# A change to a kernel

A Trainium2 kernel in raw Bass. Each change is traced through the code before it is run; then its result is given, and at the end why.

## The inputs

The reference program's inputs, by name, type and shape:

~~~text
x: float32 [4, 512, 512]
ctx_1024: float32 [4, 512, 256]
L0_xattn_in_proj_w: float32 [512, 256]
L0_xattn_conv_w: float32 [512, 1, 4]
L0_xattn_conv_b: float32 [512]
L0_xattn_x_proj_w: float32 [48, 512]
L0_xattn_dt_proj_w: float32 [512, 16]
L0_xattn_dt_proj_b: float32 [512]
L0_xattn_A_log: float32 [512, 16]
L0_xattn_D: float32 [512]
L0_ffn_gate_w: float32 [16, 512]
L0_ffn_sgate_w: float32 [1, 512]
L0_ffn_w13: float32 [16, 704, 512]
L0_ffn_w2: float32 [16, 512, 352]
L0_ffn_shared_gate_up_w: float32 [2816, 512]
L0_ffn_shared_down_w: float32 [512, 1408]
L1_xattn_in_proj_w: float32 [512, 256]
L1_xattn_conv_w: float32 [512, 4]
L1_xattn_conv_b: float32 [512]
L1_xattn_x_proj_w: float32 [48, 512]
L1_xattn_dt_proj_w: float32 [512, 16]
L1_xattn_dt_proj_b: float32 [512]
L1_xattn_A_log: float32 [512, 16]
L1_xattn_D: float32 [512]
L1_ffn_w_gate: float32 [2048, 512]
L1_ffn_w_up: float32 [2048, 512]
L1_ffn_w_down: float32 [512, 2048]
~~~

## The kernel

This version passes the check below. Parts that the changes do not touch are left out, as marked.

~~~python
import concourse.bass as bass
from concourse import mybir
from contextlib import ExitStack
F32 = mybir.dt.float32
F16 = mybir.dt.float16
BF16 = mybir.dt.bfloat16
I32 = mybir.dt.int32
U32 = mybir.dt.uint32
ALU = mybir.AluOpType
ACT = mybir.ActivationFunctionType
AX = mybir.AxisListType
ds = bass.ds
P = 128
B, L, H = 4, 512, 512
T = B * L
TT = T // P
DM = 256
DI, NS, DC, DR = 512, 16, 4, 16
KC = DI // P
HC = KC // 2
# ... lines 21 to 29 left out
NSLOT = NSTEP * P
# ... lines 31 to 38 left out
R = 4
WR = 3
IF = 2048
FC = IF // 512
FK = IF // P
STEPS = 2 * NS
# ... lines 45 to 58 left out
def shared_place(c):
    return (c + SHIFT) % CSH
class Mem:
    def __init__(self, nc, ctx, tag):
        self.nc, self.ctx, self.tag, self.sems = nc, ctx, tag, []
    def sb(self, name, shape, dt=F32):
        return self.ctx.enter_context(self.nc.sbuf_tensor(f"{self.tag}_{name}", shape, dt))
    def ps(self, name, shape, dt=F32):
        return self.ctx.enter_context(self.nc.psum_tensor(f"{self.tag}_{name}", shape, dt))
    def sem(self, name):
        self.sems.append(self.ctx.enter_context(self.nc.semaphore(f"{self.tag}_{name}")))
        return self.sems[-1]
    def clear(self):
        with self.nc.Block() as block:
            @block.sync
            def _(sp):
                for s in self.sems:
                    sp.sem_clear(s)
class Ssm:
# ... lines 78 to 84 stand in the diff
        self.w_up = m.sb("w_up", [P, DI])
        self.cw = m.sb("cw", [P, KC, DC])
        self.cb = m.sb("cb", [P, KC])
        self.db = m.sb("db", [P, KC])
        self.alog = m.sb("alog", [P, KC, NS])
        self.A = m.sb("A", [P, KC, NS])
        self.Dv = m.sb("Dv", [P, KC])
        self.ident = m.sb("ident", [P, P])
        self.U = m.sb("U", [P, dbl, KC, L])
        self.dlt = m.sb("dlt", [P, dbl, KC, L])
# ... lines 95 to 101 stand in the diff
            self.diagD = m.sb("diagD", [P, KC, P])
        if not alone:
            self.acc = self.hs[:, 0:2, :, :].rearrange("p a b t -> p (a b) t")
            self.tmp = self.hs[:, 2:4, :, :].rearrange("p a b t -> p (a b) t")
        else:
            self.acc = m.sb("acc", [P, KC, L])[:]
# ... lines 108 to 114 stand in the diff
        self.cx_in = m.sem("cx_in")
        self.a_exp = m.sem("a_exp")
        self.a_neg = m.sem("a_neg")
        self.diag_rdy = m.sem("diag_rdy")
        self.in_rdy = m.sem("in_rdy")
        self.conv_a = m.sem("conv_a")
        self.conv_v = m.sem("conv_v")
        self.u_rdy = m.sem("u_rdy")
        self.xp_rdy = m.sem("xp_rdy")
        self.dts_rdy = m.sem("dts_rdy")
        self.bc_split = m.sem("bc_split")
        self.dtz_rdy = m.sem("dtz_rdy")
        self.ar_rdy = m.sem("ar_rdy")
        self.e_rdy = m.sem("e_rdy")
        self.t_rdy = m.sem("t_rdy")
        self.q_rdy = m.sem("q_rdy")
        self.ln_rdy = m.sem("ln_rdy")
        self.d_step = m.sem("d_step")
# ... lines 133 to 138 stand in the diff
        self.prod_done = m.sem("prod_done")
        self.acc_done = m.sem("acc_done")
        self.sum_done = m.sem("sum_done")
        self.y_init = m.sem("y_init")
        self.y_out = m.sem("y_out")
# ... lines 144 to 150 stand in the diff
                         (self.cw[:], d[f"cw{l}"].rearrange("(k p) n -> p k n", p=P)),
                         (self.cb[:], d[f"cb{l}"]), (self.db[:], d[f"db{l}"]), (self.Dv[:], d[f"D{l}"]),
                         (self.alog[:], d[f"alog{l}"].rearrange("(k p) n -> p k n", p=P))]:
            sp.dma_start(dst, src).then_inc(self.loaded, 16)
    def load_ctx(self, sp, b):
        if b:
            sp.wait_ge(self.in_rdy, KC * b)
        sp.dma_start(self.cx[:], self.d["ctxT"].rearrange("(k p) n -> p k n", p=P)[:, :, b * L:(b + 1) * L])\
          .then_inc(self.cx_in, 16)
    def store_y(self, sp, y_ssm, b):
        if self.alone:
            sp.wait_ge(self.y_out, 2 * b + 2)
        else:
            sp.wait_ge(self.acc_done, (b + 1) * STEPS + R)
        sp.dma_start(y_ssm[b * L:(b + 1) * L, :].rearrange("(k p) n -> p k n", p=P),
                     self.U[:, b % self.dbl, :, :]).then_inc(self.y_dram, 16)
    def pe_start(self, pe):
        if self.alone:
            pe.sem_inc(self.sum_done, R)
        pe.wait_ge(self.loaded, 160)
    def pe_in(self, pe, b, c):
        nc, g = self.nc, b * KC + c
        pe.wait_ge(self.cx_in, 16 * (b + 1))
        if c >= 2:
            pe.wait_ge(self.conv_v, 3 * (g - 1))
        elif b:
            pe.wait_ge(self.ar_rdy, b * KC)
            if not self.alone:
                pe.wait_ge(self.scan_done, b * STEPS + self.ring)
        for k in range(2):
            mm = nc.tensor.matmul(self.pw[c % 2][:], self.w_in[:, k, c * P:(c + 1) * P], self.cx[:, k, :],
                                  start=(k == 0), stop=(k == 1))
        mm.then_inc(self.in_rdy, 1)
    def pe_x(self, pe, b, chunks=range(KC)):
        pe.wait_ge(self.u_rdy, b + 1)
        for c in chunks:
            mm = self.nc.tensor.matmul(self.pw[0][0:96 + DR, :], self.w_x[:, c, :], self.U[:, b % self.dbl, c, :],
                                       start=(c == 0), stop=(c == KC - 1))
        if c == KC - 1:
            mm.then_inc(self.xp_rdy, 1)
    def pe_dt(self, pe, b, c):
# ... lines 192 to 197 stand in the diff
                              self.low[96:96 + DR, :], start=True, stop=True).then_inc(self.dtz_rdy, 1)
    def pe_spread_b(self, pe, b, s, n):
        pe.wait_ge(self.bu_done, s + 1)
        if not self.alone:
            pe.wait_ge(self.c_evac, s + 1)
# ... lines 203 to 212 stand in the diff
        if 2 * b + half > 0:
            pe.wait_ge(self.y_out, 2 * b + half)
        for k in range(HC):
            mm = self.nc.tensor.matmul(self.pY[k][:], self.diagD[:, half * HC + k, :],
                                       self.U[:, b % self.dbl, half * HC + k, :],
                                       start=True, stop=False, skip_group_check=True)
        mm.then_inc(self.y_init, 1)
    def pe_sum(self, pe, s, j, last=False):
        pe.wait_ge(self.prod_done, s + 1 + R)
        for k in range(HC):
            mm = self.nc.tensor.matmul(self.pY[k][:], self.ident[:], self.hs[:, j, k, :],
                                       start=False, stop=last, skip_group_check=True)
        mm.then_inc(self.sum_done, 1)
    def act_start(self, act):
        nc = self.nc
        act.wait_ge(self.loaded, 160)
# ... lines 229 to 235 stand in the diff
        act.wait_ge(self.in_rdy, b * KC + c + 1)
        if b:
            act.wait_ge(self.d_step, self.d_count(b, 0))
            if not self.alone:
                act.wait_ge(self.acc_done, b * STEPS + R)
        self.nc.scalar.activation(self.acc[:, c, :], self.pw[c % 2][:], ACT.Identity,
                                  bias=self.cb[:, c:c + 1], scale=self.cw[:, c, DC - 1:DC]).then_inc(self.conv_a, 1)
    def act_u(self, act, b):
        act.wait_ge(self.conv_v, 3 * KC * (b + 1))
        if b >= self.dbl:
            act.wait_ge(self.y_dram, 16 * (b - self.dbl + 1))
        self.nc.scalar.activation(self.U[:, b % self.dbl, :, :], self.acc, ACT.Silu).then_inc(self.u_rdy, 1)
# ... lines 248 to 253 stand in the diff
        act.wait_ge(self.dtz_rdy, b * KC + c + 1)
        nc.scalar.activation(self.acc[:, c, :], self.pw[(c + 1) % 2][:], ACT.Abs, bias=self.db[:, c:c + 1])
        nc.scalar.activation(self.dlt[:, b % self.dbl, c, :], self.pw[(c + 1) % 2][:], ACT.Relu,
                             bias=self.db[:, c:c + 1]).then_inc(self.ar_rdy, 1)
    def act_e(self, act, b, h):
        act.wait_ge(self.ar_rdy, b * KC + (h + 1) * HC)
        own = self.acc[:, h * HC:(h + 1) * HC, :]
        self.nc.scalar.activation(own, own, ACT.Exp, scale=-1.0).then_inc(self.e_rdy, 1)
    def act_ln(self, act, b, h):
        act.wait_ge(self.q_rdy, 2 * b + h + 1)
        own = self.tmp[:, h * HC:(h + 1) * HC, :]
        self.nc.scalar.activation(own, own, ACT.Ln, bias=1.0).then_inc(self.ln_rdy, 1)
    def act_c(self, act, s, j):
        act.wait_ge(self.c_rdy, s + 1)
        act.wait_ge(self.prod_done, s + 1)
        self.nc.scalar.copy(self.Cs[:, j, :], self.pC[:]).then_inc(self.c_evac, 1)
    def act_exp(self, act, b, half, s, n, j):
        nc, q = self.nc, j % self.ring
        act.wait_ge(self.scan_done, s + 1)
        for k in range(HC):
            c = half * HC + k
            ex = nc.scalar.activation(self.dA[:, q, k, 1:L], self.dlt[:, b % self.dbl, c, 1:L], ACT.Exp,
                                      scale=self.A[:, c, ds(n, 1)])
        ex.then_inc(self.exp_rdy, 1)
    def act_y(self, act, b, half):
        act.wait_ge(self.sum_done, (2 * b + half + 1) * NS + R)
        for k in range(HC):
            cp = self.nc.scalar.copy(self.U[:, b % self.dbl, half * HC + k, :], self.pY[k][:])
        cp.then_inc(self.y_out, 1)
    def dve_start(self, dve):
        nc = self.nc
        dve.wait_ge(self.loaded, 160)
        for c in range(KC if self.alone else 0):
            nc.vector.tensor_scalar(self.diagD[:, c, :], self.ident[:], self.Dv[:, c:c + 1], None,
                                    ALU.mult).then_inc(self.diag_rdy, 1)
        nc.vector.memset(self.dA[:, :, :, 0:1], 0.0).then_inc(self.diag_rdy, 1)
        dve.sem_inc(self.bu_done, 1)
        dve.sem_inc(self.scan_done, self.ring)
    def dve_conv(self, dve, b, c):
        g, acc, cw = b * KC + c, self.acc, self.cw
        dve.wait_ge(self.conv_a, g + 1)
        for t in range(1, DC):
            if t > 1:
                dve.wait_ge(self.conv_v, 3 * g + t - 1)
            self.nc.vector.scalar_tensor_tensor(
                out=acc[:, c, t:L], in0=self.pw[c % 2][:, 0:L - t], scalar=cw[:, c, DC - 1 - t:DC - t],
                in1=acc[:, c, t:L], op0=ALU.mult, op1=ALU.add).then_inc(self.conv_v, 1)
    def dve_split(self, dve, b):
        V, q, part, rest, ps = self.nc.vector, 5 * b, self.bc3[:, b % self.dbl, :], self.low[64:96, :], self.pw[0]
        dve.wait_ge(self.xp_rdy, b + 1)
        V.tensor_copy(part, ps[0:96, :]).then_inc(self.bc_split, 1)
        dve.wait_ge(self.bc_split, q + 1)
        V.tensor_tensor(rest, ps[64:96, :], part[64:96, :], ALU.subtract).then_inc(self.bc_split, 1)
        V.tensor_tensor(part[32:64, :], ps[32:64, :], part[32:64, :], ALU.subtract).then_inc(self.bc_split, 1)
        dve.wait_ge(self.bc_split, q + 3)
        V.tensor_copy(part[64:96, :], rest).then_inc(self.bc_split, 1)
        dve.wait_ge(self.bc_split, q + 4)
        V.tensor_tensor(part[64:96, :], rest, part[64:96, :], ALU.subtract).then_inc(self.bc_split, 1)
    def dve_t(self, dve, b, h):
        V, e, t = self.nc.vector, self.acc[:, h * HC:(h + 1) * HC, :], self.tmp[:, h * HC:(h + 1) * HC, :]
# ... lines 314 to 317 left out
    def dve_delta(self, dve, b, h):
        V, own = self.nc.vector, slice(h * HC, (h + 1) * HC)
# ... lines 320 to 325 left out
    def dve_du(self, dve, b, h):
        V, own = self.nc.vector, slice(h * HC, (h + 1) * HC)
        dve.wait_ge(self.d_step, self.d_count(b, h) + 2)
        V.tensor_tensor(self.du[:, b % self.dbl, own, :], self.dlt[:, b % self.dbl, own, :],
                        self.U[:, b % self.dbl, own, :], ALU.mult).then_inc(self.d_step, 1)
# ... lines 331 to 333 left out
    def dve_bu(self, dve, b, half, s):
        dve.wait_ge(self.b_rdy, s + 1)
        dve.wait_ge(self.scan_done, s + self.ring)
        self.nc.vector.tensor_tensor(self.bu[:], self.du[:, b % self.dbl, half * HC:(half + 1) * HC, :],
                                     self.pB[:].unsqueeze(1).to_broadcast([P, HC, L]), ALU.mult).then_inc(self.bu_done, 1)
    def dve_scan(self, dve, s, j):
        q = j % self.ring
        dve.wait_ge(self.sum_done if self.alone else self.acc_done, s + 1)
        dve.wait_ge(self.exp_rdy, s + 1)
        dve.wait_ge(self.bu_done, s + 2)
        self.nc.vector.tensor_tensor_scan(self.hs[:, j, :, :].rearrange("p k t -> p (k t)"),
                                          self.dA[:, q, :, :].rearrange("p k t -> p (k t)"),
                                          self.bu[:].rearrange("p k t -> p (k t)"),
                                          0.0, ALU.mult, ALU.add).then_inc(self.scan_done, 1)
    def dve_step(self, dve, b, half, s, j):
        self.dve_bu(dve, b, half, s)
        self.dve_scan(dve, s, j)
    def pool_start(self, pool):
        pool.sem_inc(self.prod_done, R)
        if not self.alone:
            pool.sem_inc(self.acc_done, R)
    def pool_y_init(self, pool, b):
        U = self.U[:, b % self.dbl, :, :]
        pool.wait_ge(self.d_step, self.d_count(b + 1, 0))
        self.nc.gpsimd.tensor_tensor(U, U, self.Dv[:].unsqueeze(2).to_broadcast([P, KC, L]), ALU.mult)\
            .then_inc(self.y_init, 1)
        pool.wait_ge(self.y_init, b + 1)
    def pool_add(self, pool, b, half, s, j):
        Y = self.U[:, b % self.dbl, half * HC:(half + 1) * HC, :]
        pool.wait_ge(self.prod_done, s + 1 + R)
        pool.wait_ge(self.acc_done, s + R)
# ... lines 365 to 373 stand in the diff
        m = Mem(nc, ctx, "ssm0")
        S = Ssm(nc, m, 0, d, dbl=2, ring=R, alone=True)
        NST = B * STEPS
        NCH = NST // 2
        CW = NEX * WE // NCH
        wst = m.sb("wst", [P, 2, CW])
        whi = m.sb("whi", [P, 2, CW], F16)
        wlo = m.sb("wlo", [P, 2, CW], F16)
        x_in = m.sem("x_in")
        w_in = [m.sem(f"w_in{i}") for i in range(2)]
        hi_rdy = m.sem("hi_rdy")
        ws_rdy = m.sem("ws_rdy")
        lo_rdy = m.sem("lo_rdy")
        w_out = [m.sem(f"w_out{i}") for i in range(2)]
        AT = 25
        LAG = R - 1
        AHEAD = 2
        def cut(w, j):
            return w[:, j * CW:(j + 1) * CW]
        def place(s):
            return s // STEPS, s // NS % 2, s % NS, s % STEPS
        with nc.Block() as block:
            @block.sync
            def _(sp):
                S.load(sp)
                S.load_ctx(sp, 0)
# ... lines 400 to 405 stand in the diff
                    sp.dma_start(cut(d["w_hi"], j), whi[:, k, :]).then_inc(w_out[k], 16)
# ... lines 407 to 412 stand in the diff
                sp.wait_ge(S.y_dram, 16 * B)
            @block.tensor
            def _(pe):
                def prologue(b, at):
                    if at in (0, 1, 4, 5):
                        S.pe_in(pe, b, at if at < 4 else at - 2)
                    if at in (9, 10):
                        S.pe_x(pe, b, range(HC * (at - 9), HC * (at - 8)))
                    if at in (12, 13, 14, 15):
                        S.pe_dt(pe, b, at - 12)
                S.pe_start(pe)
                for at in range(AT):
                    prologue(0, at)
                pe.wait_ge(S.diag_rdy, KC + 1)
                for s in range(NST):
                    b, half, n, at = place(s)
# ... lines 429 to 435 stand in the diff
                        S.pe_sum(pe, s - LAG, (s - LAG) % R, last=(n == LAG - 1))
                    if b + 1 < B:
                        prologue(b + 1, at)
                for s in range(NST, NST + LAG):
                    S.pe_sum(pe, s - LAG, (s - LAG) % R, last=(s == NST + LAG - 1))
            @block.scalar
            def _(act):
                def prologue(b, at):
                    if at in (1, 2, 5, 6):
                        S.act_conv(act, b, at - 1 if at < 5 else at - 3)
                    if at == 7 and b + 1 < B:
                        S.load_ctx(act, b + 1)
                    if at == 8:
                        S.act_u(act, b)
                    if at == 11:
                        S.act_dt(act, b)
                    if at in (13, 14, 15, 16):
                        S.act_z(act, b, at - 13)
                    if at in (17, 18):
# ... lines 455 to 458 left out
                def exp(s):
                    b, half, n, _ = place(s)
                    if n == 0:
                        act.wait_ge(S.d_step, S.d_count(b, half) + 2)
                    S.act_exp(act, b, half, s, n, s % R)
                def high(j):
                    k = j % 2
                    act.wait_ge(w_in[k], 16 * (j // 2) + 16)
                    if j >= 2:
                        act.wait_ge(w_out[k], 32 * (j // 2))
                    nc.scalar.activation(whi[:, k, :], wst[:, k, :], ACT.Copy, scale=WS).then_inc(hi_rdy, 1)
                def scaled(j):
                    k = j % 2
                    act.wait_ge(hi_rdy, j + 1)
                    nc.scalar.activation(wst[:, k, :], wst[:, k, :], ACT.Copy, scale=WS).then_inc(ws_rdy, 1)
                S.act_start(act)
                for at in range(AT):
                    prologue(0, at)
                for s in range(AHEAD):
                    exp(s)
                for s in range(NST):
# ... lines 480 to 486 stand in the diff
                            S.store_y(act, y_ssm, b - 1)
                    if s % 2 == 0:
                        high(s // 2)
                    else:
                        scaled(s // 2)
                    if b + 1 < B:
                        prologue(b + 1, at)
                S.act_y(act, B - 1, 1)
                S.store_y(act, y_ssm, B - 1)
            @block.vector
            def _(dve):
                def prologue(b, at):
                    if at in (2, 3, 6, 7):
                        S.dve_conv(dve, b, at - 2 if at < 6 else at - 4)
                    if at == 11:
                        S.dve_split(dve, b)
                    if at in (18, 19):
                        S.dve_t(dve, b, at - 18)
                    if at in (21, 23):
# ... lines 506 to 511 left out
                for s in range(NST):
                    b, half, n, at = place(s)
                    if n == 0:
                        dve.wait_ge(S.d_step, S.d_count(b, half) + 3)
                    S.dve_step(dve, b, half, s, s % R)
                    if b + 1 < B:
                        prologue(b + 1, at)
            @block.gpsimd
            def _(pool):
                S.pool_start(pool)
                for s in range(NST):
                    S.pool_step(pool, s, s % R)
# ... lines 524 to 531 left out
def gate(nc, l, d, X, y_ssm, r):
    with ExitStack() as ctx:
        m = Mem(nc, ctx, f"gate{l}")
        ident = m.sb("ident", [P, P])
        Y = m.sb("Y", [P, TT, L])
# ... lines 537 to 543 left out
        G = m.sb("G", [P, TT, L])
        xn = m.sb("xn", [P, 4, H])
        wr = m.sb("wr", [P, HK, E + 1])
        pt = [m.ps(f"pt{i}", [P, KC, P]) for i in range(4)]
        pn = [m.ps(f"pn{i}", [P, HK, P]) for i in range(2)]
        plog = m.ps("plog", [P, TT, 32])
        loaded = m.sem("loaded")
        y_in = [m.sem(f"y_in{i}") for i in range(B)]
# ... lines 552 to 567 left out
        with nc.Block() as block:
            @block.sync
            def _(sp):
                sp.dma_start(ident[:], d["ident"]).then_inc(loaded, 16)
# ... lines 572 to 580 left out
            def _(dve):
# ... lines 582 to 590 left out
                nc.vector.scalar_tensor_tensor(out=nmr[:, 0, :], in0=mv[:, :, 0], scalar=-1.0, in1=rstd[:, 0, :],
                                               op0=ALU.mult, op1=ALU.mult).then_inc(ln_rdy, 1)
# ... lines 593 to 606 left out
                def layernorm(b):
# ... lines 608 to 611 left out
                    nc.vector.scalar_tensor_tensor(out=nmr[:, 1, own], in0=r["mv"][:, own, 0], scalar=-1.0,
                                                   in1=rstd[:, 1, own], op0=ALU.mult, op1=ALU.mult).then_inc(ln_rdy, 1)
                    dve.wait_ge(ln_rdy, b + 2)
                    for c in range(KC):
# ... lines 616 to 619 left out
                        nc.vector.tensor_scalar(xn[:, i % 4, :], X[:, i, :], rstd[:, 1, i:i + 1], nmr[:, 1, i:i + 1],
                                                ALU.mult, ALU.add).then_inc(xn_rdy, 1)
                add(0)
                add(1)
                for b in range(B):
                    if l == 0:
                        layernorm(b)
                    if b + 2 < B:
                        add(b + 2)
            @block.scalar
            def _(act):
                for b in range(B):
# ... lines 632 to 644 left out
                def evac(b):
                    for c in range(KC):
# ... lines 647 to 650 left out
                        nc.scalar.copy(xT[:, i % 4, :, :], pn[i % 2][:]).then_inc(xT_rdy, 1)
                if l == 0:
                    second(0)
                    second(1)
                    for b in range(B):
                        evac(b)
                        if b + 2 < B:
                            second(b + 2)
                    act.wait_ge(lg_rdy, TT)
                    nc.scalar.copy(r["logit"][:], plog[:, :, 0:E + 1]).then_inc(lg_out, 1)
            @block.gpsimd
            def _(pool):
                for i in range(TT):
                    pool.wait_ge(y_in[i // KC], 16)
                    pool.wait_ge(g_rdy, i + 1)
                    nc.gpsimd.tensor_tensor(Y[:, i, :], Y[:, i, :], G[:, i, :], ALU.mult).then_inc(yg_rdy, 1)
            @block.tensor
            def _(pe):
                pe.wait_ge(loaded, NLOAD)
                def y_transpose(b):
                    pe.wait_ge(yg_rdy, (b + 1) * KC)
                    for t in range(KC):
# ... lines 673 to 675 left out
                        for c in range(KC):
                            tr = nc.tensor.transpose(pt[i % 4][:, c, :], Y[:, b * KC + c, t * P:(t + 1) * P], ident[:])
                        tr.then_inc(tr_rdy, 1)
                def router(b):
                    for t in range(KC):
# ... lines 681 to 684 left out
                        for k in range(HK):
                            tr = nc.tensor.transpose(pn[i % 2][:, k, :], xn[:, i % 4, k * P:(k + 1) * P], ident[:])
# ... lines 687 to 696 left out
                for b in range(B):
                    if b + 2 < B:
# ... lines 699 to 702 left out
def routing(nc, d, r):
    with ExitStack() as ctx:
# ... lines 705 to 738 left out
        pr_ = m.ps("pr", [P, TT * E])
        pc = m.ps("pc", [P, TT * E])
        pi = m.ps("pi", [P, NSTEP])
# ... lines 742 to 750 left out
        with nc.Block() as block:
            @block.sync
            def _(sp):
                for dst, n in [(tri, "tri"), (ones, "ones"), (e_of, "e_of"), (thr, "thr"), (col, "col"), (tok, "tok")]:
                    sp.dma_start(dst[:], d[n]).then_inc(loaded, 16)
                sp.dma_start(turn[:], d["turn"]).then_inc(loaded, 16)
                for c in range(CSH):
                    for z, src in enumerate((d["w_hi"], d["w_lo"])):
                        to = (2 * shared_place(c) + z) * WC
                        for a, n, e, i in shared_pieces(c):
                            w = src[:, (E + e) * WE:(E + e + 1) * WE]
# ... lines 762 to 768 left out
            def _(act):
# ... lines 770 to 773 left out
            def _(dve):
# ... lines 775 to 783 left out
                V.tensor_tensor(ex[:], logit, mx[:].unsqueeze(2).to_broadcast([P, TT, E]), ALU.subtract).then_inc(mx_rdy, 1)
# ... lines 785 to 787 left out
                own(V.tensor_tensor(ex[:], ex[:], ri[:].unsqueeze(2).to_broadcast([P, TT, E]), ALU.mult))
# ... lines 789 to 795 left out
                for k in range(TOPK):
                    q = V.tensor_tensor(oh[:, k, :, :], e_of[:].unsqueeze(1).to_broadcast([P, TT, E]),
                                        idf[:, :, k:k + 1].to_broadcast([P, TT, E]), ALU.is_equal)
# ... lines 799 to 808 left out
                own(V.tensor_tensor(cmp[:], off[:, TT, :].unsqueeze(2).to_broadcast([P, E, TT]),
                                    thr[:].unsqueeze(1).to_broadcast([P, E, TT]), ALU.is_gt))
                own(V.reduce_sum(nt[:], cmp[:], AX.X))
                own(V.tensor_scalar(nt[:], nt[:], 1.0, None, ALU.max))
                own(V.tensor_tensor_scan(incl[:], one_e[:], nt[:], 0.0, ALU.mult, ALU.add))
                own(V.tensor_tensor(start[:], incl[:], nt[:], ALU.subtract))
                own(V.scalar_tensor_tensor(out=base[:], in0=start[:].unsqueeze(1).to_broadcast([P, TT, E]), scalar=float(P),
                                           in1=off[:, 0:TT, :], op0=ALU.mult, op1=ALU.add))
                own(V.tensor_tensor(base[:], base[:], pr_[:].rearrange("p (t e) -> p t e", e=E), ALU.add))
                for k in range(TOPK):
                    q = V.tensor_tensor(oh[:, k, :, :], oh[:, k, :, :], base[:], ALU.mult)
# ... lines 820 to 829 left out
                for g in range(TT * TOPK):
# ... lines 831 to 834 left out
                    V.tensor_scalar(ohs[:, g % 4, :], col[:, 0:NSTEP], stf[:, i, k:k + 1], tok[:, i:i + 1],
                                    ALU.is_equal, ALU.mult).then_inc(oh_rdy, 1)
                own(V.tensor_tensor(scm[:], start[0:1, :].unsqueeze(1).to_broadcast([1, NSTEP, E]),
                                    col[0:1, 0:NSTEP].unsqueeze(2).to_broadcast([1, NSTEP, E]), ALU.is_le))
# ... lines 839 to 841 left out
                own(V.tensor_tensor(scm[:], scm[:], turn[:].unsqueeze(1).to_broadcast([1, NSTEP, E]), ALU.mult))
# ... lines 843 to 847 left out
            def _(pe):
# ... lines 849 to 859 left out
def experts_and_ssm(nc, d, r, X, y_ssm):
    with ExitStack() as ctx:
        m = Mem(nc, ctx, "moe")
        S = Ssm(nc, m, 1, d, dbl=1, ring=2, alone=False)
        ident = S.ident
# ... lines 865 to 880 left out
        pgu = [m.ps(f"pgu{i}", [P, 512]) for i in range(2)]
        pys = [m.ps(f"pys{i}", [P, H]) for i in range(2)]
        px = m.ps("px", [P, HK, P])
        pg, pu, py = pgu[0][:, 0:IE], pgu[1][:, 0:IE], pys[0]
# ... lines 885 to 914 left out
        PRO = 5
        PER = PRO + STEPS
        NE0 = B * PER - NSTEP
# ... lines 918 to 925 left out
        def step(b, at):
            return b * STEPS + at - PRO, (at - PRO) // NS, (at - PRO) % NS
        with nc.Block() as block:
            @block.sync
            def _(sp):
# ... lines 931 to 936 left out
                for n in range(E):
# ... lines 938 to 943 left out
                    for z, src in enumerate((d["w_hi"], d["w_lo"])):
                        sp.dma_start(Wx[:, (n + 1) % WR, z, :], src[:, n * WE:(n + 1) * WE]).then_inc(w_in, 16)
                    sp.wait_ge(w_in, 32 * (n + 1))
                    sp.sem_inc(w_rdy, 1)
                sp.wait_ge(S.y_dram, 16 * B)
            @block.gpsimd
            def _(pool):
# ... lines 951 to 955 left out
                for slot in range(NU + NSTEP):
# ... lines 957 to 967 left out
                    s, half, n = step(b, at)
                    if at == PRO:
                        S.pool_y_init(pool, b)
                    else:
                        S.pool_add(pool, b, (at - PRO - 1) // NS, s - 1, (s - 1) % R)
                    S.pool_step(pool, s, s % R)
                    if at == PER - 1:
                        S.pool_add(pool, b, half, s, s % R)
            @block.tensor
            def _(pe):
                def sx_transpose(i):
# ... lines 979 to 981 left out
                    for k in range(HK):
                        tr = nc.tensor.transpose(px[:, k, :], xg[:, i % 2, k * P:(k + 1) * P], ident[:])
# ... lines 984 to 1012 left out
                def x_transpose(g):
                    pe.wait_ge(xg_in[g % 2], 16 * (g // 2) + 16)
                    pe.wait_ge(xl_rdy, g) if g else pe.wait_ge(sx_lo, TT)
                    for k in range(HK):
                        tr = nc.tensor.transpose(px[:, k, :], xg[:, g % 2, k * P:(k + 1) * P], ident[:])
                    tr.then_inc(tx_rdy, 1)
                def down(g, w):
                    pe.wait_ge(htl_rdy, g + 1)
                    pe.wait_ge(py_read, g) if g else pe.wait_ge(s_y, TT)
                    for q, (_, n) in enumerate(ICH):
# ... lines 1023 to 1026 left out
                def h_transpose(g):
                    pe.wait_ge(hh_rdy, g + 1)
                    pe.wait_ge(htl_rdy, g) if g else pe.wait_ge(s_y, TT)
                    for q, (o, n) in enumerate(ICH):
                        tr = nc.tensor.transpose(ph[0:n, q, :], hh[:, o:o + n], ident[:])
                    tr.then_inc(th_rdy, 1)
                def up(g, w, n, between):
                    pe.wait_ge(xl_rdy, g + 1)
                    pe.wait_ge(w_rdy, n)
                    for k in range(HK):
                        if k == 2:
                            between()
                        for xt, z in ((xth, 0), (xth, 1), (xtl, 0)):
                            for ps, o in ((pg, 0), (pu, IE)):
                                mm = nc.tensor.matmul(ps, xt[:, k, :], w_of(w, z, P, k * 2 * IE + o, IE),
# ... lines 1042 to 1047 left out
                for slot in range(NU + NSTEP):
                    g = slot - NU
                    b, at = entry(slot)
                    s, half, n = step(b, at) if at is not None and at >= PRO else (None, None, None)
# ... lines 1052 to 1056 left out
                    def spread_c():
                        if s is not None:
                            S.pe_spread_c(pe, b, s, n)
# ... lines 1060 to 1099 left out
            def _(act):
# ... lines 1101 to 1112 left out
                def sh_high(u):
# ... lines 1114 to 1116 left out
                    nc.scalar.copy(hsh[:, u % 3, :], pgu[u % 2][:, TS:2 * TS]).then_inc(s_hi, 1)
# ... lines 1118 to 1120 left out
                def h_hi(g):
                    act.wait_ge(th_rdy, g + 1)
                    nc.scalar.copy(hth[:, 0:2, :], ph[:, 0:2, :])
                    nc.scalar.copy(hth[0:96, 2, :], ph[0:96, 2, :]).then_inc(hth_rdy, 1)
# ... lines 1125 to 1138 left out
                for slot in range(NU + NSTEP):
                    g = slot - NU
                    b, at = entry(slot)
                    s, half, n = step(b, at) if at is not None and at >= PRO else (None, None, None)
# ... lines 1143 to 1146 left out
                    if s is not None:
                        if at == PRO:
                            act.wait_ge(S.d_step, S.d_count(b + 1, 0))
                        S.act_exp(act, b, half, s, n, s % R)
# ... lines 1151 to 1161 left out
                    if s is not None:
                        S.act_c(act, s, s % R)
# ... lines 1164 to 1170 left out
                    if at == 1:
                        S.act_conv(act, b, 2)
                        S.act_conv(act, b, 3)
                        if b + 1 < B:
# ... lines 1175 to 1190 left out
                S.store_y(act, y_ssm, B - 1)
# ... lines 1192 to 1194 left out
            def _(dve):
                def sx_low(i):
# ... lines 1197 to 1199 left out
                    nc.vector.scalar_tensor_tensor(out=xsl[:, t % 2, :, own], in0=px[:], scalar=XS, in1=xsh[:, t % 2, :, own],
                                                   op0=ALU.mult, op1=ALU.subtract).then_inc(sx_lo, 1)
                def sh_silu_up(u):
                    g_, u_, s_ = pgu[u % 2][:, 0:TS], pgu[u % 2][:, TS:2 * TS], sgs[:, u % 2, 0:TS]
                    dve.wait_ge(s_sg, u + 1)
                    nc.vector.scalar_tensor_tensor(out=s_, in0=s_, scalar=1.0, in1=g_,
                                                   op0=ALU.add, op1=ALU.mult).then_inc(s_t1, 1)
                    dve.wait_ge(s_t1, u + 1)
                    nc.vector.scalar_tensor_tensor(out=u_, in0=u_, scalar=0.5 * HS / (XS * WS) ** 2, in1=s_,
                                                   op0=ALU.mult, op1=ALU.mult).then_inc(s_hh, 1)
# ... lines 1210 to 1213 left out
                def sh_y(t):
                    dve.wait_ge(s_dn, CSH * (t + 1))
                    for q in range(2):
                        i = 2 * t + q
                        nc.vector.scalar_tensor_tensor(out=X[:, i, :], in0=pys[q][:], scalar=sigs[:, i:i + 1], in1=X[:, i, :],
                                                       op0=ALU.mult, op1=ALU.add).then_inc(s_y, 1)
                def x_lo(g):
                    dve.wait_ge(xh_rdy, g + 1)
                    nc.vector.scalar_tensor_tensor(out=xtl[:], in0=px[:], scalar=XS, in1=xth[:],
                                                   op0=ALU.mult, op1=ALU.subtract).then_inc(xl_rdy, 1)
# ... lines 1224 to 1228 left out
                def silu_up(g):
                    dve.wait_ge(sg_rdy, g + 1)
                    nc.vector.scalar_tensor_tensor(out=sg, in0=sg, scalar=1.0, in1=pg,
                                                   op0=ALU.add, op1=ALU.mult).then_inc(gt_rdy, 1)
                    dve.wait_ge(gt_rdy, g + 1)
                    nc.vector.scalar_tensor_tensor(out=hh, in0=pu, scalar=0.5 * HS / (XS * WS) ** 2, in1=sg,
                                                   op0=ALU.mult, op1=ALU.mult).then_inc(hh_rdy, 1)
                nc.vector.tensor_scalar(sigs[:], r["sig"][:], 1.0 / (HS * WS), None, ALU.mult).then_inc(sg_scl, 1)
# ... lines 1237 to 1240 left out
                for slot in range(NU + NSTEP):
                    g = slot - NU
                    b, at = entry(slot)
                    s, half, n = step(b, at) if at is not None and at >= PRO else (None, None, None)
                    if g >= 0:
                        x_lo(g)
                    if s is not None:
                        if at == PRO:
                            dve.wait_ge(S.d_step, S.d_count(b + 1, 0))
                        S.dve_bu(dve, b, half, s)
# ... lines 1251 to 1255 left out
                    if s is not None:
                        S.dve_scan(dve, s, s % R)
# ... lines 1258 to 1281 left out
def combine(nc, d, r, X, Wq, wsc):
    with ExitStack() as ctx:
# ... lines 1284 to 1287 left out
        W = m.sb("W", [P, NP, IF])
# ... lines 1289 to 1293 left out
        pa = m.ps("pa", [P, 4])
# ... lines 1295 to 1306 left out
        src = [d[n].rearrange("(k p) n -> k p n", p=P)[k] for n in ("w_gate", "w_up") for k in range(4)]
        src += [d["w_down"].rearrange("(g k p) n -> g p k n", k=4, p=P)[k] for k in range(4)]
        with nc.Block() as block:
            @block.sync
            def _(sp):
                sp.dma_start(ones[:], d["ones"]).then_inc(ones_in, 16)
                for n in range(NP):
                    dst = W[:, n, :] if n < 8 else W[:, n, :].rearrange("p (k n) -> p k n", k=4)
                    sp.dma_start(dst, src[n]).then_inc(w_in[n], 16)
            @block.gpsimd
            def _(pool):
# ... lines 1318 to 1325 left out
            def _(pe):
# ... lines 1327 to 1330 left out
            def _(act):
# ... lines 1332 to 1344 left out
            def _(dve):
# ... lines 1346 to 1355 left out
                def scales():
                    dve.wait_ge(all_rdy, 1)
                    V.tensor_scalar(wsc[:], pa[:, 0:3], 1.0 / (H * IF), EPS, ALU.mult, ALU.add).then_inc(sc_rdy, 1)
# ... lines 1359 to 1363 left out
                for g in range(TT * TOPK):
# ... lines 1365 to 1368 left out
                    V.scalar_tensor_tensor(out=X[:, i, :], in0=yr[:, g % NR, :], scalar=r["w8"][:, i, k:k + 1],
                                           in1=X[:, i, :], op0=ALU.mult, op1=ALU.add).then_inc(used, 1)
# ... lines 1371 to 1379 left out
def quant_ffn(nc, d, r, X, Wq, wsc, out):
    with ExitStack() as ctx:
        m = Mem(nc, ctx, "ffn")
        ident = m.sb("ident", [P, P], BF16)
# ... lines 1384 to 1398 left out
        pg = [m.ps(f"pg{i}", [P, 512]) for i in range(2)]
        pu = [m.ps(f"pu{i}", [P, 512]) for i in range(2)]
        pt = [m.ps(f"pt{i}", [P, 8, P], BF16) for i in range(2)]
        pd = m.ps("pd", [P, H])
# ... lines 1403 to 1426 left out
        with nc.Block() as block:
            @block.sync
            def _(sp):
                sp.dma_start(ident[:], d["ident_bf"]).then_inc(loaded, 16)
# ... lines 1431 to 1435 left out
            def _(dve):
# ... lines 1437 to 1446 left out
                V.scalar_tensor_tensor(out=nmr[:], in0=mv[:, :, 0], scalar=-1.0, in1=rstd[:], op0=ALU.mult,
                                       op1=ALU.mult).then_inc(ln_rdy, 1)
                def x_scale(i):
# ... lines 1450 to 1452 left out
                    own(V.tensor_scalar(s[:, 1:2], s[:, 0:1], 1.0 / 127.0, EPS, ALU.mult, ALU.add))
                    V.tensor_scalar(s[:, 3:4], s[:, 1:2], wsc[:, 0:1], None, ALU.mult)
                    V.tensor_scalar(s[:, 4:5], s[:, 1:2], wsc[:, 1:2], None, ALU.mult)
                    V.reciprocal(s[:, 2:3], s[:, 1:2]).then_inc(xs_rdy, 1)
                def add(i):
                    dve.wait_ge(dn_rdy, i + 1)
                    V.scalar_tensor_tensor(out=X[:, i, :], in0=pd[:], scalar=sh[:, i, 3:4], in1=X[:, i, :],
                                           op0=ALU.mult, op1=ALU.add).then_inc(x_rdy, 1)
                x_scale(0)
                x_scale(1)
                for i in range(TT):
                    dve.wait_ge(xs_rdy, i + 1)
                    for f in range(FC):
                        g, own_f = i * FC + f, gg[:, i % 2, f * 512:(f + 1) * 512]
                        dve.wait_ge(sg_rdy, g + 1)
                        V.scalar_tensor_tensor(out=own_f, in0=pu[g % 2][:], scalar=sx[:, i, 4:5], in1=own_f,
                                               op0=ALU.mult, op1=ALU.mult).then_inc(gh_rdy, 1)
# ... lines 1470 to 1475 left out
                    own(V.tensor_scalar(s[:, 1:2], s[:, 0:1], 1.0 / 127.0, EPS, ALU.mult, ALU.add))
                    V.tensor_scalar(s[:, 3:4], s[:, 1:2], wsc[:, 2:3], None, ALU.mult)
# ... lines 1478 to 1482 left out
                    for a in range(2):
                        half = slice(a * IF // 2, (a + 1) * IF // 2)
                        dve.wait_ge(rnd_rdy, 2 * i + a + 1)
                        V.tensor_scalar(hq[:, i % 2, half], gg[:, i % 2, half], -ROUND, 127.0, ALU.add,
# ... lines 1487 to 1491 left out
            def _(act):
# ... lines 1493 to 1505 left out
                def x_evac(i):
                    act.wait_ge(tx_rdy, i + 1)
                    nc.scalar.copy(xqT[:, i % 2, :, :], pt[0][:, 0:HK, :]).then_inc(xqT_rdy, 1)
                def h_evac(i, a):
                    act.wait_ge(th_rdy, 2 * i + a + 1)
                    nc.scalar.copy(hqT[:, i % 2, 8 * a:8 * a + 8, :], pt[a][:]).then_inc(hqT_rdy, 1)
# ... lines 1512 to 1516 left out
                for i in range(TT):
# ... lines 1518 to 1533 left out
                    for a in range(2):
                        half = gg[:, i % 2, a * IF // 2:(a + 1) * IF // 2]
                        nc.scalar.activation(half, half, ACT.Identity, bias=rnd[:], scale=sh[:, i, 2:3]).then_inc(rnd_rdy, 1)
# ... lines 1537 to 1539 left out
            def _(pool):
# ... lines 1541 to 1547 left out
            def _(pe):
                pe.wait_ge(loaded, 16)
                def x_transpose(i):
# ... lines 1551 to 1553 left out
                    for k in range(HK):
                        tr = nc.tensor.transpose(pt[0][:, k, :], xq[:, i % 2, k * P:(k + 1) * P], ident[:])
                    tr.then_inc(tx_rdy, 1)
                def h_transpose(i, a):
# ... lines 1558 to 1562 left out
                    for k in range(8):
                        o = (8 * a + k) * P
                        tr = nc.tensor.transpose(pt[a][:, k, :], hq[:, i % 2, o:o + P], ident[:])
# ... lines 1566 to 1576 left out
                for i in range(TT):
                    pe.wait_ge(xqT_rdy, i + 1)
                    for f in range(FC):
                        g = i * FC + f
                        if g >= 2:
                            pe.wait_ge(gh_rdy, g - 1)
                        for ps, w in ((pg, 0), (pu, 1)):
                            for k in range(HK):
                                mm = nc.tensor.matmul(ps[g % 2][:], xqT[:, i % 2, k, :], Wq[w][:, k, f * 512:(f + 1) * 512],
                                                      start=(k == 0), stop=(k == HK - 1))
                        mm.then_inc(gu_rdy, 1)
                        if i and f in (1, 2):
                            h_transpose(i - 1, f - 1)
                    if i + 1 < TT:
                        x_transpose(i + 1)
                    if i:
                        down(i - 1)
                for a in range(2):
                    h_transpose(TT - 1, a)
                down(TT - 1)
def bass_program(nc, d, out):
# ... lines 1598 to 1603 stand in the diff
        X = m.sb("X", [P, TT, H])
        ssm_first(nc, d, X, y_ssm)
        r = {
            "xn_d": nc.dram_tensor("xn_d", (T, H), F32).ap(),
            "y_d": nc.dram_tensor("y_d", (NSLOT, H), F32).ap(),
            "mv": m.sb("mv", [P, TT, 2]),
            "logit": m.sb("logit", [P, TT, E + 1]),
            "sig": m.sb("sig", [P, TT]),
            "w8": m.sb("w8", [P, TT, 8]),
            "pos": m.sb("pos", [P, TT, TOPK], U32),
            "idx": m.sb("idx", [P, NSTEP], U32),
            "tab": m.sb("tab", [1, 2, NSTEP], I32),
            "first": m.sb("first", [1, E], I32),
            "sw_in": [m.sem(f"sw_in{c}") for c in range(CSH)],
        }
        gate(nc, 0, d, X, y_ssm, r)
        with nc.sbuf_tensor("all_Wreg", [P, 2 * CSH * WC], F16) as Wreg:
            r["Wreg"] = Wreg
            routing(nc, d, r)
# ... lines 1623 to 1628 left out
def layouts(inputs):
# ... lines 1630 to 1633 left out
    d = {
        "x": c(a["x"].reshape(T, H)),
        "ctxT": c(a["ctx_1024"].reshape(T, DM).T),
        "ident": np.eye(P, dtype=np.float32),
        "sel": c((p[:96, None, None] % (2 * NS) == np.arange(2 * NS)[None, :, None])
                 * np.ones((1, 1, P))).astype(mybir.dt.np(BF16)),
    }
    d.update({
# ... lines 1642 to 1650 left out
        "tab": np.array([[g // TT + 1, g // TT % WR, g % TT] if g < NA else [0] * 3
                         for g in range(NALL)], np.int32).T.copy()[None],
# ... lines 1653 to 1658 left out
    for l in range(2):
        w = {k[len(f"L{l}_xattn_"):]: v for k, v in a.items() if k.startswith(f"L{l}_xattn_")}
# ... lines 1661 to 1682 left out
def kernel(**inputs):
# ... lines 1684 to 1688 left out
    aps = {k[3:]: nc.dram_tensor(k, v.shape, mybir.dt.from_np(v.dtype), kind="ExternalInput").ap()
           for k, v in arrays.items()}
    out = nc.dram_tensor("out_0_dram", (T, H), F32, kind="ExternalOutput").ap()
    bass_program(nc, aps, out)
    r = run_bass_kernel_spmd(nc, [arrays], core_ids=[0])
    return r.results[0]["out_0_dram"].reshape(B, L, H)
~~~

## The check

Each version is built for the chip and then run in the instruction-level simulator with its race detector on. The run must end, and the outputs must be finite and agree with the reference within bounds. A version can fail by a data race, a semaphore race, a deadlock, NaN or inf, wrong values, a read of memory that it has not written, or a refusal by the build. The simulator fills memory that was never written with NaN and refuses most reads of bytes that still belong to an earlier tile.

## Change 1, to the kernel above

~~~diff
--- before.py
+++ after.py
@@ -78,7 +78,8 @@
     def __init__(self, nc, m, l, d, dbl, ring, alone):
         self.alone = alone
         self.nc, self.l, self.d, self.dbl, self.ring = nc, l, d, dbl, ring
-        self.sel = m.sb("sel", [96, 2 * NS, P], BF16)
+        nsel = NS if alone else 2 * NS
+        self.sel = m.sb("sel", [96, nsel, P], BF16)
         self.cx = m.sb("cx", [P, 2, L])
         self.w_in = m.sb("w_in", [P, 2, DI])
         self.w_x = m.sb("w_x", [P, KC, 96 + DR])
@@ -95,7 +96,7 @@
         self.du = m.sb("du", [P, dbl, KC, L])
         self.bc3 = m.sb("bc3", [96, dbl, L], BF16)
         self.low = m.sb("low", [P, L])
-        self.Cs = m.sb("Cs", [P, R, L])
+        self.Cs = m.sb("Cs", [P, NS if alone else R, L])
         self.dA = m.sb("dA", [P, ring, HC, L])
         self.hs = m.sb("hs", [P, R, HC, L])
         if alone:
@@ -108,7 +109,7 @@
             self.tmp = m.sb("tmp", [P, KC, L])[:]
         self.bu = m.ps("bu", [P, HC, L])
         self.pB = m.ps("pB", [P, L])
-        self.pC = m.ps("pC", [P, L]) if alone else self.pB
+        self.pC = None if alone else self.pB
         self.pY = [m.ps(f"pY{k}", [P, L]) for k in range(HC)] if alone else None
         self.pw = [m.ps(f"pw{i}", [P, L]) for i in range(2)] if alone else [self.bu[:, k, :] for k in range(2)]
         self.loaded = m.sem("loaded")
@@ -133,6 +134,9 @@
         self.b_rdy = m.sem("b_rdy")
         self.c_rdy = m.sem("c_rdy")
         self.c_evac = m.sem("c_evac")
+        self.cf_rdy = m.sem("cf_rdy")
+        self.cd_in = m.sem("cd_in")
+        self.cs_in = [m.sem(f"cs_in{n}") for n in range(NS if alone else 0)]
         self.exp_rdy = m.sem("exp_rdy")
         self.bu_done = m.sem("bu_done")
         self.scan_done = m.sem("scan_done")
@@ -144,7 +148,7 @@
         self.y_dram = m.sem("y_dram")
     def load(self, sp):
         d, l = self.d, self.l
-        for dst, src in [(self.ident[:], d["ident"]), (self.sel[:], d["sel"]),
+        for dst, src in [(self.ident[:], d["ident"]), (self.sel[:], d["sel"][:, 0:NS if self.alone else 2 * NS, :]),
                          (self.w_in[:], d[f"w_in{l}"].rearrange("(k p) n -> p k n", p=P)),
                          (self.w_x[:], d[f"w_x{l}"].rearrange("(k p) n -> p k n", p=P)),
                          (self.w_up[96:96 + DR, :], d[f"w_up{l}"]),
@@ -192,6 +196,8 @@
         pe.wait_ge(self.dts_rdy, b + 1)
         if c == 1:
             pe.wait_ge(self.bc_split, 5 * (b + 1))
+            if self.alone:
+                pe.wait_ge(self.cf_rdy, b + 1)
         if c >= 2:
             pe.wait_ge(self.ar_rdy, b * KC + c - 1)
         self.nc.tensor.matmul(self.pw[(c + 1) % 2][:], self.w_up[96:96 + DR, c * P:(c + 1) * P],
@@ -203,10 +209,7 @@
         self.nc.tensor.matmul(self.pB[:], self.sel[:, ds(n, 1), :], self.bc3[:, b % self.dbl, :],
                               start=True, stop=True).then_inc(self.b_rdy, 1)
     def pe_spread_c(self, pe, b, s, n):
-        if self.alone:
-            pe.wait_ge(self.c_evac, s + 1)
-        else:
-            pe.wait_ge(self.bu_done, s + 2)
+        pe.wait_ge(self.bu_done, s + 2)
         self.nc.tensor.matmul(self.pC[:], self.sel[:, ds(n + NS, 1), :], self.bc3[:, b % self.dbl, :],
                               start=True, stop=True).then_inc(self.c_rdy, 1)
     def pe_y_init(self, pe, b, half):
@@ -229,7 +232,8 @@
         nc.scalar.activation(self.alog[:], self.alog[:], ACT.Exp).then_inc(self.a_exp, 1)
         act.wait_ge(self.a_exp, 1)
         nc.scalar.activation(self.A[:], self.alog[:], ACT.Copy, scale=-1.0).then_inc(self.a_neg, 1)
-        act.sem_inc(self.c_evac, 1)
+        if not self.alone:
+            act.sem_inc(self.c_evac, 1)
         act.wait_ge(self.a_neg, 1)
         act.wait_ge(self.diag_rdy, KC + 1 if self.alone else 1)
     def act_conv(self, act, b, c):
@@ -248,6 +252,10 @@
     def act_dt(self, act, b):
         act.wait_ge(self.xp_rdy, b + 1)
         self.nc.scalar.copy(self.low[96:96 + DR, :], self.pw[0][96:96 + DR, :]).then_inc(self.dts_rdy, 1)
+        if self.alone:
+            if b:
+                act.wait_ge(self.cd_in, 16 * b)
+            self.nc.scalar.copy(self.low[0:2 * NS, :], self.pw[0][0:2 * NS, :]).then_inc(self.cf_rdy, 1)
     def act_z(self, act, b, c):
         nc = self.nc
         act.wait_ge(self.u_rdy, b + 1)
@@ -365,9 +373,14 @@
         self.nc.gpsimd.tensor_tensor(Y, Y, self.hs[:, j, :, :], ALU.add).then_inc(self.acc_done, 1)
     def pool_step(self, pool, s, j):
         pool.wait_ge(self.scan_done, s + 1 + self.ring)
-        pool.wait_ge(self.c_evac, s + 2)
+        if self.alone:
+            i = s % NS
+            pool.wait_ge(self.cs_in[i], 16 * (s // STEPS + 1))
+        else:
+            i = j
+            pool.wait_ge(self.c_evac, s + 2)
         self.nc.gpsimd.tensor_tensor(self.hs[:, j, :, :], self.hs[:, j, :, :],
-                                     self.Cs[:, j:j + 1, :].to_broadcast([P, HC, L]), ALU.mult)\
+                                     self.Cs[:, i:i + 1, :].to_broadcast([P, HC, L]), ALU.mult)\
             .then_inc(self.prod_done, 1)
 def ssm_first(nc, d, X, y_ssm):
     with ExitStack() as ctx:
@@ -400,6 +413,16 @@
                 for j in range(2):
                     sp.dma_start(wst[:, j, :], cut(d["w_all"], j)).then_inc(w_in[j], 16)
                 sp.dma_start(X[:], d["x"].rearrange("(i p) n -> p i n", p=P)).then_inc(x_in, 16)
+                def c_spread(b, n):
+                    if n == 0:
+                        sp.wait_ge(S.cf_rdy, b + 1)
+                        sp.dma_start(d["c_d"][b], S.low[NS:2 * NS, :]).then_inc(S.cd_in, 16)
+                        sp.wait_ge(S.cd_in, 16 * (b + 1))
+                    if b:
+                        sp.wait_ge(S.prod_done, R + (b - 1) * STEPS + NS + n + 1)
+                    sp.dma_start(S.Cs[:, n, :], d["c_d"][b, n:n + 1, :].to_broadcast([P, L])).then_inc(S.cs_in[n], 16)
+                for n in range(NS):
+                    c_spread(0, n)
                 for j in range(NCH):
                     k = j % 2
                     sp.wait_ge(lo_rdy, j + 1)
@@ -407,6 +430,10 @@
                     sp.dma_start(cut(d["w_lo"], j), wlo[:, k, :]).then_inc(w_out[k], 16)
                     if j + 2 < NCH:
                         sp.dma_start(wst[:, k, :], cut(d["w_all"], j + 2)).then_inc(w_in[k], 16)
+                    b, half, n, _ = place(2 * j)
+                    if half and b + 1 < B:
+                        c_spread(b + 1, n)
+                        c_spread(b + 1, n + 1)
                 sp.wait_ge(x_in, 16)
                 for k in range(2):
                     sp.wait_ge(w_out[k], 16 * NCH)
@@ -429,7 +456,6 @@
                     if at == 0:
                         pe.wait_ge(S.bc_split, 5 * (b + 1))
                     S.pe_spread_b(pe, b, s, n)
-                    S.pe_spread_c(pe, b, s, n)
                     if n == LAG:
                         S.pe_y_init(pe, b, half)
                     if s >= LAG:
@@ -480,7 +506,6 @@
                     b, half, n, at = place(s)
                     if s + AHEAD < NST:
                         exp(s + AHEAD)
-                    S.act_c(act, s, s % R)
                     if n == LAG - 1 and s >= NS:
                         S.act_y(act, b - 1 + half, 1 - half)
                         if not half:
@@ -1598,6 +1623,7 @@
     d = dict(d)
     for name in ("w_hi", "w_lo"):
         d[name] = nc.dram_tensor(name, (P, NEX * WE), F16).ap()
+    d["c_d"] = nc.dram_tensor("c_d", (B, NS, L), F32).ap()
     y_ssm = nc.dram_tensor("y_ssm", (T, L), F32).ap()
     with ExitStack() as ctx:
         m = Mem(nc, ctx, "all")
~~~

### Trace

1. The hunks, in order.
- `__init__`: `sel` shrinks to `[96, 16, P]` when alone. `Cs` grows from 4 to 16 slots when alone. `pC` becomes None when alone.
- New semaphores `cf_rdy`, `cd_in`, and 16 `cs_in` when alone.
- `load`: the `sel` source is sliced.
- `pe_dt`: at c == 1 an extra wait on `cf_rdy`.
- `pe_spread_c`: the alone branch goes.
- `act_start`: the `c_evac` seed only when not alone.
- `act_dt`: a second ACT copy, `pw[0][0:32]` to `low[0:32]`, increments `cf_rdy`.
- `pool_step`: alone reads `Cs[:, s % 16]` after `cs_in`.
- `ssm_first` sync block: `c_spread` sends `low[16:32]` to `c_d[b]` and broadcasts rows into `Cs`. The PE and ACT loops lose `pe_spread_c` and `act_c`.
- `bass_program`: new DRAM tensor `c_d` of `(4, 16, 512)`.

2. Does the shortened `sel` still cover its readers? `pe_spread_b` uses `ds(n, 1)` with n = 0..15, within 16. `pe_spread_c` used n + 16, and its only call in `ssm_first` is deleted. The source slice `d["sel"][:, 0:16, :]` matches the destination. `load` still issues ten DMAs, so `loaded` reaches 160. The second Ssm keeps 32 columns and `pB` as `pC`. Closed.

3. Are rows 16..31 of `pw[0]` the values of C? `sel` selects `p % 32 == n`, so the 96 rows hold three copies of B (0..15) and C (16..31). `dve_split` takes the high part from rows 0..31 and residuals from the other copies of the same fp32 value. `low[16:32]` therefore holds C in fp32, and the sum of three bf16 parts is replaced by that value. `low[64:96]` is DVE's `rest` and `low[96:112]` the dt rows, so the new rows overlap neither.

4. Is `low[16:32]` reused safely? For b = 1 ACT waits `cd_in` 16, met by the first `c_d` store. For b = 3 it waits 48, met by the store for b = 2. The store itself waits `cf_rdy` b + 1, which the copy raises. Closed by `act.wait_ge(self.cd_in, 16 * b)`.

5. Are the DRAM round trip and `Cs` ordered? At n == 0 sync waits `cd_in` 16·(b + 1) before any row of `c_d[b]` is read, and later rows follow that wait. The Trainium skill's DMA page says a full increment means the data landed. Each batch has its own `c_d[b]`.
For `Cs`, take b = 1, n = 0: the wait is R + 0 + 16 + 0 + 1 = 21. `prod_done` starts at 4 and product s raises it to s + 5, so 21 means product 16, the second and last read of slot 0 in batch 0. For b = 3, n = 15 the wait is 4 + 64 + 16 + 15 + 1 = 100, product 95, the last of batch 2. The pool at s = 0 waits `cs_in[0]` 16, and at s = 32 waits 32. The waits match in both directions.

6. Can sync deadlock? `c_spread(0, n)` waits for `cf_rdy` 1 only after the printed loads of `wst` and `X`, and the ACT prologue's first `act_dt` needs PE and the initial loads only. In the main loop j = 8 has 2j = 16, half 1, n = 0, so rows 0 and 1 of batch 1 go out there. `cf_rdy` 2 comes from the prologue at s = 11. Row 1 waits for product 17, whose `Cs` slot was filled in batch 0. The load of `wst` for j + 2 is issued before `c_spread`, so ACT's later `high` is not held behind it. At j = 15 rows 14 and 15 go out, needed at s = 46 and 47. Batch 3 is cut by `b + 1 < B`. The producer of `lo_rdy` is left out, but nothing printed closes a cycle.

7. Which waits left with the removed calls? `act_c` waited `c_rdy` and `prod_done`; `pe_spread_c` waited `c_evac`. ACT's `dA` reuse is held by `scan_done`, with ring 4. `pB` reuse is held by `bu_done`. `hs` reuse is held by `sum_done` in `dve_scan`. The old `pC` tensor has no user left. No remaining alone wait uses `c_evac` or `c_rdy`.

8. Space: `Cs` adds 12 × 2 KiB and `sel` gives back 4 KiB, so 20 KiB net. The printed ssm0 tensors come to about 151 KiB and `X` to 32 KiB, about 183 KiB. `wst`, `whi` and `wlo` depend on `NEX` and `WE`, which are left out, so no total is formed. `Cs[:, i:i + 1, :]` is an SBUF operand for GpSimd and is legal, as is the DMA from partitions 16..31.

9. The new PSUM read: `self.nc.scalar.copy(self.low[0:2 * NS, :], self.pw[0][0:2 * NS, :])`. Is it ordered against PE? `pe_x` ends with `xp_rdy`, for which `act_dt` waits. The next write to `pw[0]` is `pe_dt` at c == 1, since `(1 + 1) % 2` is 0, and it now waits `cf_rdy` b + 1. PE is closed on both sides.

10. Is it ordered against DVE? `dve_split` waits `xp_rdy` b + 1 and runs `V.tensor_copy(part, ps[0:96, :])` with `ps = self.pw[0]`. `pw[0]` is `[P, 512]` fp32, one 2 KiB bank. The DVE copy covers quadrants 0, 1 and 2.
Before the change ACT read only `[96:112]`, quadrant 3, so the two engines shared the bank but no quadrant. Now ACT also reads quadrant 0. `act_dt` has no wait on `bc_split`, and `dve_split` has none on `cf_rdy` or `dts_rdy`. The `cd_in` wait for b ≥ 1 concerns the previous batch. Both engines are released by the same `xp_rdy`.

11. Could timing keep them apart? For b = 0 ACT first copies the dt rows: by the Trainium skill's VectorE page about (172 + 512) / 1.2 = 570 ns. The DVE copy from PSUM takes about (120 + 512) / 0.96 = 658 ns. The second ACT copy begins before the DVE copy ends if both start at `xp_rdy`. Even without that overlap, no semaphore orders the pair.

12. Does a pair of reads matter? The Trainium skill's PSUM page says any two different engines on one bank and quadrant collide, ScalarE read with VectorE read included, and that colliding reads mostly return wrong data. The visible neighbouring accesses respect this: `dve_conv` waits `conv_a` behind ACT's read of the same bank, and `silu_up` waits `sg_rdy`. Whether the check's detector counts two reads is not shown by the printed lines, so this is strong but not certain.

13. Weighing: the semaphore counts, `Cs` slots, DRAM order and sync progress all close. The one open item is ACT's new read of quadrant 0 of `pw[0]` beside DVE's split, unordered in all four batches and met first in the prologue of batch 0. The forecast is a PSUM bank conflict there; a pass remains possible if pairs of reads are not counted.

Verdict before the run: it fails with a data race (chance of passing: 42 in 100).

### Result

The version failed with a data race.

~~~text
PsumBankConflict: PSUM bank conflict (core 0): Activation READ(ssm0_pw0) and the earlier DVE READ(ssm0_pw0) both use PSUM bank 5, partitions 0-31, and nothing orders them: the earlier instruction is DVE instruction #18 and engine Activation is only synchronized with DVE instructions through #17.
Prior Instruction I-2210 : DVE TensorCopy wait:S[ssm0_xp_rdy]>=1 out=[dt.bfloat16@ssm0_bc3_set:[[1024, 96], [1, 512]]] in=[dt.float32@ssm0_pw0_set:[[512, 96], [1, 512]]]  update:S[ssm0_bc_split]++1
Current Instruction I-1276 : ACT TensorCopy out=[dt.float32@ssm0_low_set:[[512, 32], [1, 512]]] in=[dt.float32@ssm0_pw0_set:[[512, 32], [1, 512]]]  update:S[ssm0_cf_rdy]++1
~~~

## Trying a fix

Step 10 found this: I-2210 is the split's first copy, I-1276 the added ACT copy, both on bank 5, partitions 0-31, released by `xp_rdy`. ACT must wait for that copy, `bc_split` `5 * b + 1`; the split's later PSUM reads use only quadrants 1 and 2.

~~~diff
--- before.py
+++ after.py
@@ -256,4 +256,5 @@
             if b:
                 act.wait_ge(self.cd_in, 16 * b)
+            act.wait_ge(self.bc_split, 5 * b + 1)
             self.nc.scalar.copy(self.low[0:2 * NS, :], self.pw[0][0:2 * NS, :]).then_inc(self.cf_rdy, 1)
     def act_z(self, act, b, c):
~~~

Five increments per batch make `5 * b + 1` the first copy of batch b, and DVE waits on that count before the next ones, so the semaphore is not racy. DVE reaches the split at step 11 using exponentials ACT issued by step 9, so no cycle shows. The remaining risk is a fault hidden behind the first, in the `c_d` round trip, the `Cs` reuse or the left-out `lo_rdy` work; a pass is likelier. Chance of passing: 83 in 100.

The patched version passed the check.

The pass confirms that this wait removes the conflict and the check met no second fault behind it; the patched version was not run on a chip. The patch cures the fault: a real semaphore now orders the two reads. It gives up their overlap, keeps the whole change, and still lets ACT's copy run beside the split's later reads in other quadrants. The printed code shows no other place to mend.

## Why change 1 failed

The deciding rule is the one that step 12 names: two engines on one bank and quadrant with nothing ordering them conflict, reads included. Before the change, `act_dt` read only quadrant 3 of `pw[0]` while the split read quadrants 0 to 2, so the quadrant border was the protection. On a chip, overlapping copies would risk `PSUM_COLLISION` and mostly wrong data.

The trace in hindsight. The forecast was right, and by the reported cause; step 10 decided it.

Steps 4, 5 and 11 hold: the `Cs` reuse counts of step 5 (21 and 100), the `cd_in` values of step 4 and the 570 and 658 ns estimates of step 11 recompute. Step 6 is too narrow where it says that the first `act_dt` "needs PE and the initial loads only". Its `xp_rdy` also rests on ACT's `u_rdy` and, through `conv_v`, on DVE's convolution. No cycle follows from that. Its remark on ACT's later `high` holds for j + 2 only: the load for j + 3 is issued after that `c_spread`. No printed cycle follows there either, since the products awaited use exponentials that ACT issues before that `high`.

The failing run settles step 12's doubt: the checker does count a pair of reads. It shows the conflict in batch 0 only; for step 13's other three batches the code is the sole evidence. That run also settles that the space left open in step 8 suffices, since the version was built and ran. The patched version's pass agrees with steps 4 to 7 on ordering and progress.

Step 3 leaned on the unprinted `w_x` layout, step 6 on the unprinted producer of `lo_rdy`, and step 12's `silu_up` example on the unprinted producer of `sg_rdy`.

To carry over. When a change adds a TensorE, ScalarE or VectorE access to a PSUM tile, list every other engine's access to that bank and 32-partition quadrant, reads included, and find the wait or chain of waits that orders the two. A shared wait on the producer orders neither reader against the other.
